# A change to a kernel

A Trainium2 kernel in raw Bass. Each change is traced through the code before it is run; then its result is given, and at the end why.

## The inputs

From the reference program:

~~~python
kernel_name = 'mk_adaln_ffn_d2_seqx_r8_7a10b1'
~~~

The reference program's inputs, by name, type and shape:

~~~text
x: float32 [128, 32, 128]
cond_8: float32 [128, 8]
L0_cond_W_base: float32 [128, 128]
L0_cond_b_base: float32 [128]
L0_cond_As: float32 [8, 16, 128]
L0_cond_Bs: float32 [8, 128, 16]
L0_ffn_weight: float32 [128, 128]
L0_ffn_gamma: float32 [128]
L0_ffn_beta: float32 [128]
L1_cond_skill_gate: float32 [8, 128, 512]
L1_cond_skill_up: float32 [8, 128, 512]
L1_cond_skill_down: float32 [8, 512, 128]
L1_cond_shared_gate: float32 [128, 512]
L1_cond_shared_up: float32 [128, 512]
L1_cond_shared_down: float32 [512, 128]
L1_ffn_w_gate: float32 [384, 128]
L1_ffn_w_up: float32 [384, 128]
L1_ffn_w_down: float32 [128, 384]
~~~

## The kernel

This version passes the check below. Parts that the changes do not touch are left out, as marked.

~~~python
from contextlib import ExitStack
import concourse.bass as bass
from concourse import mybir
F32 = mybir.dt.float32
F32R = mybir.dt.float32r
BF16 = mybir.dt.bfloat16
I32 = mybir.dt.int32
I16 = mybir.dt.int16
U16 = mybir.dt.uint16
U32 = mybir.dt.uint32
ALU = mybir.AluOpType
ACT = mybir.ActivationFunctionType
X = mybir.AxisListType.X
XY = mybir.AxisListType.XY
ADD, SUB, MUL = ALU.add, ALU.subtract, ALU.mult
T = 32
E = 8
PT = 16
NT = 30
WIDE = 6
NARROW = 14
NM = WIDE + NARROW
NSLOT = PT * NT
XR = 4
DW = 136
RM = 12582912.0
J0 = 2
WRING = 5
class Waits:
    def __init__(self, e):
        self.e, self.passed = e, {}
    def wait_ge(self, sem, n):
        if n > self.passed.get(sem.name, 0):
            self.e.wait_ge(sem, n)
            self.passed[sem.name] = n
def program(nc, x, cond, Wb, bb, As, Bs, fw, gamma, beta, sg, su, sd, hg, hu, hd, wg, wu, wd, out):
    ctx = ExitStack()
    with ctx:
        base = 16512
        off = [base]
        def at(name, shape, dt, o=None):
            n = 2 if dt in (BF16, I16, U16) else 4
            for d in shape[1:]:
                n *= d
            n = (n + 31) // 32 * 32
            if o is None:
                o = off[0]
                off[0] += n
            assert o + n <= 229344, (name, o + n)
            return nc.alloc_sbuf_tensor_at(name, shape, dt, offset=o)
        def sem(name):
            return ctx.enter_context(nc.semaphore(name))
        ps = ctx.enter_context(nc.psum_tensor("ps", [128, 4096], F32))
        bank = [ps[:, 512 * i:512 * i + 512] for i in range(8)]
        X1 = at("X1", [128, T, 128], F32)
        WT = at("WT", [128, 2, 2, 512], F32R, base)
        identF = at("identF", [128, 128], F32)
        WQ = at("WQ", [128, 9, 128], F32)
        S = at("S", [128, 192], F32)
# ... lines 60 to 64 left out
        WD = at("WD", [128, 2, E * 512], F32R)
        Wr = at("Wr", [128, 3, 2, 2, 512], F32R)
        RX = off[0]
        XT = at("XT", [128, 2, T, 128], F32R)
        C = at("C", [128, T * DW], F32)
        RH = off[0]
# ... lines 71 to 74 left out
        RQ = off[0]
        xg = at("xg", [128, XR, 2, PT * T], F32R)
        off[0] = RQ + 24576
        tern = at("tern", [128, 128], BF16)
        RS = off[0]
        SHh = [at(f"SHh{m}", [128, 512], F32R) for m in range(2)]
        SHl = [at(f"SHl{m}", [128, 512], F32R) for m in range(2)]
        SD = at("SD", [128, 2, 512], F32R)
        WFh = at("WFh", [128, 6, 128], F32R)
        WFl = at("WFl", [128, 6, 128], F32R)
        WFd = at("WFd", [128, 3, 128], F32)
        colI = at("colI", [1, NSLOT], I32)
        Wt = at("Wt", [128, NSLOT], F32)
# ... lines 88 to 95 left out
        xTh = at("xTh", [128, 3, 512], F32R)
# ... lines 97 to 108 left out
        ones = at("ones", [128, 128], F32)
        tri = at("tri", [128, 128], F32)
        ctr = at("ctr", [128, 128], F32)
        Pm = at("Pm", [128, NSLOT], F32)
        iof = at("iof", [128, NSLOT], F32)
        ioi = at("ioi", [128, NSLOT], I32)
        vint = at("vint", [128, NSLOT + 8], I32)
        vneg = at("vneg", [128, NSLOT], F32, off[0] - 4 * (NSLOT + 8))
        tmpQ = at("tmpQ", [128, NSLOT], F32, off[0] - 8 * NSLOT - 4 * 8)
        bcI = at("bcI", [128, 1], I32)
        bcF = at("bcF", [128, 1], F32)
        etF = at("etF", [1, 32], F32)
        ST = at("ST", [128, 2, 8], F32)
        KC = at("KC", [128, 8], F32)
# ... lines 123 to 125 left out
        WbTh = at("WbTh", [128, 128], F32R)
# ... lines 127 to 129 left out
        BT = at("BT", [128, 128], F32)
        w2T = at("w2T", [128, 128], F32)
        grow = at("grow", [1, 3, 128], F32)
        KS = at("KS", [128, 4, 2, 12], F32)
        RT = at("RT", [128, 8, 8], F32)
# ... lines 135 to 141 left out
        xnT = at("xnT", [128, T * 128], F32, RQ)
# ... lines 143 to 146 left out
        U = at("U", [128, 3, 4096], F32, R1 + 49152)
        G = at("G", [128, 3, 4096], F32, RH)
        tS = at("tS", [128, 4, 1024], F32, R1)
        U_i = at("U_i", [128, 3, 4096], I16, R1)
        UA = at("UA", [128, 12, 1024], I16, R1 + 16384)
# ... lines 152 to 155 left out
        xscr = nc.dram_tensor("xscr", (128, T * 128), F32, kind="Internal").ap()
        wscr = nc.dram_tensor("wscr", (E * 128, 2048), F32, kind="Internal").ap()
# ... lines 158 to 168 left out
        p_xt, p_wt, p_rows, p_hid, p_z, p_var, p_rst, p_route, p_w2 = (
            sem(n) for n in ("p_xt", "p_wt", "p_rows", "p_hid", "p_z", "p_var", "p_rst", "p_route", "p_w2"))
        a_exp, a_xh, a_wt, a_rows, a_sq, a_zg, a_beta, a_whi = (
            sem(n) for n in ("a_exp", "a_xh", "a_wt", "a_rows", "a_sq", "a_zg", "a_beta", "a_whi"))
        d_xl, d_wt, d_rows, d_hid, d_var, d_xn, d_mx1 = (
            sem(n) for n in ("d_xl", "d_wt", "d_rows", "d_hid", "d_var", "d_xn", "d_mx1"))
        d_rt, d_w2, d_hot, d_absw, d_place, d_parts, d_tern, d_ord, d_et = (
            sem(n) for n in ("d_rt", "d_w2", "d_hot", "d_absw", "d_place", "d_parts", "d_tern", "d_ord", "d_et"))
        k_tab, d_tab, p_tab, d_sel = sem("k_tab"), sem("d_tab"), sem("p_tab"), sem("d_sel")
        k_whi, k_wlo, k_rst = sem("k_whi"), sem("k_wlo"), sem("k_rst")
        d_col, p_max, d_top, d_inv = sem("d_col"), sem("p_max"), sem("d_top"), sem("d_inv")
        d_sc = sem("d_sc")
# ... lines 181 to 187 left out
        d_bits, k_zero, p_wf, a_wf, d_wf, d_mxc = (
            sem(n) for n in ("d_bits", "k_zero", "p_wf", "a_wf", "d_wf", "d_mxc"))
        a_ci, k_ci, k_xch, k_cf, k_xcl, d_xcl = (
            sem(n) for n in ("a_ci", "k_ci", "k_xch", "k_cf", "k_xcl", "d_xcl"))
# ... lines 192 to 197 left out
        QSC, XSC, XIV, XPQ = 1, 2, 3, 4
        GSC, GIV, GIX, GPQ, GPR, USC, UIV, UIX = range(5, 13)
        YSC, YIV, YIX, OUS, OUR, OSC, ORC, OIX = range(13, 21)
        RMC, ONE = S4[:, 36:37], S4[0:1, 40:41]
        A0, A1, AZ, AV, AR = (bank[0], bank[1]), bank[2], bank[3], bank[4], (bank[5], bank[7])
        BG, BU, BY, BX = (bank[0], bank[1]), (bank[2], bank[3]), (bank[4], bank[5]), (bank[6], bank[7])
        NG, NR, HK = 2 * E, 2 * E + 3, 4 * J0
        IOTA, PART, TRI0, IDENT, TRI, CTR, HALVES, MEAN, NONE, PLACES = 3, 4, 5, 6, 7, 8, 9, 10, 11, 12
        SPLITS = (0, 2, 2, 1, 2, 1, 2, 1, 1, 2, 3, 2)
        NP = sum(SPLITS[:9])
        LARGEST = {10: 0, 12: 1, 14: 2, 18: 3, 22: 4, 26: 5, 32: 6, 33: 7}
        WDS = {0: (0,), 1: (1, 2), 2: (3,), 3: (4, 5), 4: (6,), 5: (7,)}
        WTURN = (20, 22, 24)
        SPAN = {"": slice(0, 512), "a": slice(0, 256), "b": slice(256, 512)}
        def stored(k):
            return 16 * len(range(k, NG, WRING))
        WHY = "made from the slots' rows alone"
        def on_pool(m):
            return m < 4 or (HK <= m <= 29 and m % 2 == 0)
        def low_at(m):
            return (k_shl if on_pool(m) else d_shl), sum(on_pool(x) == on_pool(m) for x in range(m + 1))
        def c_there(j):
            return (a_ci, j + 1) if j < 3 else (k_ci, j - 2)
        def c_low_there(j):
            return (k_xcl, j // 2 - 1) if j in (5, 7) else (d_xcl, (1, 2, 3, 4, 5, 0, 6)[j])
        def cols(j):
            return slice(512 * j, 512 * j + 512)
        def wide_c(A):
            return A.rearrange("p (t b) -> p t b", t=4)
        def group(j):
            return C[:, 4 * DW * j:4 * DW * (j + 1)].rearrange("p (t b) -> p t b", t=4)[:, :, 0:128]
        def spot(r):
            return C[:, bass.ds(r, T, step=DW)]
        def place(n):
            return (n if n < HK else n + 2) % 4
        def half(q, h):
            return slice(256 * (q % 2) + 128 * h, 256 * (q % 2) + 128 * h + 128)
        TILES = [16, 17, 0, 18, 19, 1, 20, 21, 2, 22, 23, 3, 24, 25, 4, 26, 27, 5, 28, 29]
        def size(i):
            return 16 if TILES[i] < 16 else 12
        def pair(s):
            return s % 2
        def rows(A, s, b=0):
            return A[:, 2 * b:2 * b + 2, 0:T * size(s // 2)]
        def x_half(a, j):
            return XT[:, a, 4 * j:4 * j + 4, :].rearrange("p t b -> p (t b)")
        Sb = S4[:, 0:36]
        w9 = WQ[:, :, :].rearrange("p k (q i) -> p (k q) i", i=32)
        def wide(c):
            return c.rearrange("p (q a) -> p q a", a=1).broadcast_to([128, 36, 32])
        SX, IX, SU, IU, SG_, IG, SGQ, S2, I2, S3, I3, SXQ, SGR, TMP, MXC, MXG, MXU, MX2, MX3, RC = range(44, 64)
        GM, UM, G2M, OM = 66, 78, 90, 104
        def col(k):
            return S[:, k:k + 1]
        def slot(s):
            return ps[:, 1024 * s:1024 * s + 1024]
        def sloti(s):
            return slot(s).bitcast(I32)
        def pc(p):
            return slice(1024 * p, 1024 * p + 1024)
        HALF = {"": slice(0, 1024), "a": slice(0, 512), "b": slice(512, 1024)}
        ORDER = [(q, jp) for jp in range(4) for q in range(3)]
        PIECE = [4 * q + jp for q, jp in ORDER]
        POOLED = (1, 3, 5, 7, 8, 10)
# ... lines 262 to 266 left out
        PE_ORDER = "u0 u1 gt gsp u2 u3 u4 u5 u6 u7 u8 u9 u10 u11 ut usp".split()
        ACT_ORDER = ("e0 e1 q0 e2 s0 e3 s3 e4 s1 e5 e6 q2 e7 e8 s2 e9 s5 q6 s7 e10 e11 s6 q4 q9 s4 s10 s9 A8 s8 A7 q11 A3 s11 A2 "
                     "A6 A0 A10 A4 A5 A9 A1 Q0 Q1 Q2 Q3 Q4 Q5 Q6 Q7 Q8 Q9 Q10 A11 Q11").split()
        DVE_ORDER = ("gtop gsc r2 r1 y0 r0 r4 m0 r5 r3 r6 r7 m1 r9 y2 r8 r10 m2 r11 um m5 utop y6 usc m3 y4 y9 m6 m9 m4 m10 "
                     "y11 m11 m7 m8").split()
        POOL_ORDER = ("q7 q1 q3 t0 q10 t3 t1 y1 q5 y3 t2 t5 y5 t7 q8 t6 y7 t4 t9 t10 t8 y10 t11 y8 "
                      "v0 v1 v2 v3 v4 v5 v6 v7 v8 v9 v10 v11").split()
        OF = {0: 2, 2: 3, 4: 3, 6: 2, 9: 1, 11: 3}
        def nth(order, step):
            return sum(k[0] == step[0] and k[1:2].isdigit() for k in order[:order.index(step) + 1])
        TAKEN = [int(k[1:]) for k in POOL_ORDER if k[0] == "t" and int(k[1:]) in POOLED]
        def pooled_nth(step):
            return sum(k[0] == step[0] and int(k[1:]) in POOLED for k in POOL_ORDER[:POOL_ORDER.index(step) + 1] if k[1:].isdigit())
        def runs(j):
            kinds = [4 * q + j // 2 in POOLED for q in range(3)]
            cuts = [q for q in range(3) if q == 0 or kinds[q] != kinds[q - 1]] + [3]
            return [(a_, b_, kinds[a_]) for a_, b_ in zip(cuts, cuts[1:])]
        def part(j, a_, b_):
            return ps[:, 1536 * (j % 2):1536 * (j % 2) + 1536].bitcast(I32).rearrange("p (q n) -> p q n", q=3)[:, :, 128 * a_:128 * b_]
        PARTS = [(0, 1, 2, 3, 4), (0, 2, 4), (0, 2, 4)] + 5 * [(0, 4)]
        OPARTS = [sum(len(x) - 1 for x in PARTS[:j + 1]) for j in range(8)]
        def o_part(j, t):
            return (OPARTS[j - 1] if j else 0) + sum(x <= t for x in PARTS[j][:-1])
        def home(j, t):
            return bank[0 if (j, t // 2) == (7, 1) else 6 + j % 2]
        block = ctx.enter_context(nc.Block())
        @block.tensor
        def _(e):
            w = Waits(e)
            def turn(o_, i_):
                return e.transpose(o_, i_, identF[:, :])
            def mm(o_, l, r, start=True, stop=True):
                return e.matmul(o_, l, r, start=start, stop=stop, skip_group_check=True)
            def busy(k, B, w_, x_):
                for _ in range(k):
                    mm(B, w_, x_)
            def turn_max(k, B, src):
                w.wait_ge(d_col, k + 1)
                turn(B[0:1, 0:128], src).then_inc(p_max, 1)
            def spread_max(k, B):
                w.wait_ge(d_top, k + 1)
                mm(B[:, 128:129], ONE.broadcast_to([1, 128]), S4[0:1, 41 + k:42 + k]).then_inc(p_max, 1)
# ... lines 309 to 313 left out
            def hidden(i):
                b = i % 3
                w.wait_ge(a_xh, i + 1)
                w.wait_ge(d_wt, 1)
                if i >= 1:
                    w.wait_ge(d_hid, i)
                mm(A1, AsTh[:, :], xTh[:, b, :], True, False)
                mm(A1, AsTl[:, :], xTh[:, b, :], False, False)
                w.wait_ge(d_xl, i + 1)
                mm(A1, AsTh[:, :], xTl[:, b, :], False, True).then_inc(p_hid, 1)
            def turns(i):
                w.wait_ge(s_x[0 if i == 0 else (i + 2) // 2], 16)
                if i >= 2:
                    w.wait_ge(d_xl, i - 1)
                for t in range(4):
                    last = turn(A0[i % 2][:, 128 * t:128 * t + 128], X1[:, 4 * i + t, :])
                last.then_inc(p_xt, 1)
            for n in range(12):
# ... lines 332 to 389 left out
                if 0 <= i < 8:
# ... lines 391 to 393 left out
                    if i >= 1:
                        w.wait_ge(d_var, i)
                    for t in range(4):
                        last = mm(AV[:, t:t + 1], sq[:, i % 2, 128 * t:128 * t + 128], KC[:, 4:5])
                    last.then_inc(p_var, 1)
                i = n - 3
                if 0 <= i < 8:
                    w.wait_ge(k_rst, i + 1)
                    w.wait_ge(d_rows, 3)
                    if i >= 2:
                        w.wait_ge(d_xn, i - 1)
                    for t in range(4):
                        B = A0[1] if i == 7 and t >= 2 else AR[i % 2]
# ... lines 407 to 409 left out
                    last.then_inc(p_rst, 1)
            w.wait_ge(d_tab, 1)
            w.wait_ge(d_var, 8)
            mm(bank[4][0:1, 0:NSLOT], ones[:, 0:1], tmpQ[:, :]).then_inc(p_tab, 1)
            w.wait_ge(a_zg, 8)
            w.wait_ge(d_sel, 2)
            mm(bank[3][:, 0:NSLOT], ones[:, :], tmpP[:, :], True, False)
            mm(bank[3][:, 0:NSLOT], ones[:, :], iof[:, :], False, True).then_inc(p_tab, 1)
            busy(4, bank[2], WbTh[:, :], xTh[:, 0, :])
            turn_max(0, bank[6], S[:, 180:181])
            busy(1, bank[2], WbTh[:, :], xTh[:, 0, :])
            spread_max(0, bank[6])
            def shared_up(n):
                j, q, b = n // 4, n % 4, n % 2
                ws = slice(128 * q, 128 * q + 128)
                w.wait_ge(d_xt, j + 1)
                w.wait_ge(k_wlo, NR - 1)
                if n >= 2:
                    w.wait_ge(a_sg, n - 1)
                if n == 1:
                    w.wait_ge(d_tab, 3)
                mm(BG[b], SHh[0][:, ws], x_half(0, j), True, False)
                mm(BG[b], SHl[0][:, ws], x_half(0, j), False, False)
                mm(BG[b], SHh[0][:, ws], x_half(1, j), False, True).then_inc(p_sg, 1)
                if n >= 2:
                    w.wait_ge(d_sh, n - 1)
                mm(BU[b], SHh[1][:, ws], x_half(0, j), True, False)
                mm(BU[b], SHl[1][:, ws], x_half(0, j), False, False)
                mm(BU[b], SHh[1][:, ws], x_half(1, j), False, True).then_inc(p_su, 1)
            def shared_down(m):
                j, q = m // 4, m % 4
# ... lines 441 to 489 left out
            def down(s):
                i, h = divmod(s, 2)
                n = T * size(i)
                Z = BY[i % 2][:, 0:n]
# ... lines 494 to 613 left out
                busy(k, *wx)
            turn_max(5, bank[7], col(MX3))
            spread_max(5, bank[7])
            busy(8, *wx)
            w.wait_ge(a_wf, 3)
            for j in range(8):
                if j >= 2:
# ... lines 621 to 631 left out
        def _(e):
            w = Waits(e)
            def cp(o_, i_):
                return e.tensor_copy(o_, i_)
            def tt(o_, a, b, op):
                return e.tensor_tensor(o_, a, b, op)
            def ts(o_, a, s1, s2, op0, op1=ALU.bypass):
                return e.tensor_scalar(o_, a, s1, s2, op0, op1)
            def stt(o_, a, s, b, op0, op1):
                return e.scalar_tensor_tensor(out=o_, in0=a, scalar=s, in1=b, op0=op0, op1=op1)
            def red(o_, i_, op, absv=False):
                return e.tensor_reduce(o_, i_, X, op, apply_absolute_value=absv)
            def low(o_, a, hi):
                return tt(o_, a, hi.bitcast(F32), SUB)
            def top(k, B):
                w.wait_ge(p_max, 2 * k + 1)
                red(S4[0:1, 41 + k:42 + k], B[0:1, 0:128], ALU.max).then_inc(d_top, 1)
            routed = 0
            def step(ins):
                nonlocal routed
                ins.then_inc(d_rt, 1)
                routed += 1
                return routed
# ... lines 655 to 670 left out
            def narrow(i):
                b = i % 3
                w.wait_ge(a_xh, i + 1)
                if i >= 3:
                    w.wait_ge(p_z, i - 2)
                low(xTl[:, b, :], A0[i % 2], xTh[:, b, :]).then_inc(d_xl, 1)
            def hidden(i):
                w.wait_ge(p_hid, i + 1)
                w.wait_ge(d_w2, 2)
                if i >= 2:
                    w.wait_ge(p_z, i - 1)
                tt(hs[:, i % 2, :].rearrange("p (t b) -> p t b", t=4), A1.rearrange("p (t b) -> p t b", t=4),
                   w2T[:, :].rearrange("p (a b) -> p a b", a=1).broadcast_to([128, 4, 128]), MUL).then_inc(d_hid, 1)
            def scaled(i):
                if 0 <= i < 8:
                    for h in "ab" if i == 7 else ("",):
                        w.wait_ge(p_rst, i + 1 + (h == "b"))
                        w.wait_ge(a_zg, i + 1)
                        tt(xnT[:, cols(i)][:, SPAN[h]], (A0[1] if h == "b" else AR[i % 2])[:, SPAN[h]], xnT[:, cols(i)][:, SPAN[h]], MUL).then_inc(d_xn, 1)
            def after(*counts):
                w.wait_ge(d_rt, max(counts))
            KA, KB = KS[:, 3, 0, 4:12], KS[:, 3, 1, 4:12]
            for n in range(12):
# ... lines 694 to 763 left out
                if n == 7:
                    w.wait_ge(k_const, PART)
                    cp(bcF[:, :], bcI[:, :]).then_inc(d_place, 1)
                    after(n_tmp)
                    n_tmp = step(ts(tmpP[:, :], iof[:, :], S[:, 42:43], None, ALU.is_equal))
                    after(n_tmp)
                    stt(Pm[:, :], iof[:, :], S[:, 43:44], tmpP[:, :], ALU.is_equal, ADD).then_inc(d_place, 1)
                if n == 8:
                    w.wait_ge(d_parts, 1)
                    n_ = step(tt(tsc[:, :], tpos[:, :], fwr[:, :], MUL))
                    w.wait_ge(d_rt, n_)
                    red(S[:, 47:48], tsc[:, :], ADD).then_inc(d_parts, 1)
                    w.wait_ge(d_place, 2)
                    ts(tmpP[:, :], iof[:, :], S[:, 42:43], S[:, 38:39], ALU.is_equal, MUL).then_inc(d_sel, 1)
                if n == 9:
                    w.wait_ge(d_sel, 1)
                    after(n_et)
                    ts(iof[:, :], iof[:, :], S[:, 43:44], S[:, 39:40], ALU.is_equal, MUL).then_inc(d_sel, 1)
                    w.wait_ge(p_route, 3)
                    cp(ordI[:, :], bank[6][0:1, 0:NSLOT]).then_inc(d_ord, 1)
                if n == 10:
                    w.wait_ge(k_tab, 1)
                    stt(tmpQ[:, :], vneg[:, :], bcF[:, :], Pm[:, :], ADD, MUL).then_inc(d_tab, 1)
                if 2 <= n and n - 1 < 8:
                    hidden(n - 1)
                if n == 2:
                    w.wait_ge(a_rows, 2)
                    w.wait_ge(d_rows, 1)
                    tt(KC[:, 6:7], KC[:, 5:6], S[:, 8:9], MUL).then_inc(d_rows, 1)
                    w.wait_ge(p_route, 1)
                    step(cp(S[:, 72:80], bank[6][:, 0:8]))
                    n_all = step(cp(S[:, 80:88], bank[6][:, 8:16]))
                    n_ = step(ts(S[:, 88:96], bank[6][:, 8:16], 1.0 / 16, 15.0 / 32, MUL, ADD))
                    w.wait_ge(s_fw, 16)
                    red(S[:, 10:11], fwr[:, :], ADD, True).then_inc(d_absw, 1)
                    w.wait_ge(d_rt, n_)
                    n_c = step(ts(S[:, 88:96], S[:, 88:96], RM, RM, ADD, SUB))
                    w.wait_ge(d_rt, n_c)
                    n_ = step(stt(S[:, 96:104], S[:, 88:96], 16.0, S[:, 80:88], MUL, SUB))
                    w.wait_ge(d_rt, n_)
                    n_ = step(ts(S[:, 96:104], S[:, 96:104], 0.25, -0.375, MUL, ADD))
                i = n - 4
                if 0 <= i < 8:
                    for h in "ab" if i == 7 else ("",):
                        w.wait_ge(a_beta, i + 1 + (h == "b"))
                        m = 183 if h == "b" else 184 + i
                        red(S[:, m:m + 1], xnT[:, cols(i)][:, SPAN[h]], ALU.max, True).then_inc(d_mx1, 1)
                i = n - 2
                if 0 <= i < 8:
                    w.wait_ge(p_var, i + 1)
                    if i >= 2:
                        w.wait_ge(k_rst, i - 1)
                    ts(ST[:, i % 2, 0:4], AV[:, 0:4], 1.0, 1e-5, MUL, ADD).then_inc(d_var, 1)
                scaled(n - 3)
                if n == 4:
                    w.wait_ge(p_route, 2)
                    n_ = step(ts(S[:, 44:45], bank[6][:, 16:17], 0.7 / 16384, None, MUL))
                    n_4 = step(tt(etC[:, 0:16, :], iof[0:1, 0:16].rearrange("p (t a) -> p t a", a=1).broadcast_to([1, 16, 7]),
# ... lines 822 to 839 left out
                if n == 7:
# ... lines 841 to 843 left out
                    after(n_)
                    red(S[:, 46:47], tsc[:, :], ADD).then_inc(d_parts, 1)
                if n == 8:
                    after(n_5, n_7)
# ... lines 848 to 853 left out
                    after(n_et)
                    step(ts(etI[:, 0, 0:NT + 1], etF[:, 0:NT + 1], 512.0, None, MUL))
                    ts(etI[:, 1, 0:NT], etF[:, 0:NT], 128.0, None, MUL).then_inc(d_et, 1)
                if n == 10:
                    w.wait_ge(p_route, 4)
                    n_ = step(ts(S[:, 140:141], bank[6][:, 18:19], 1.0, None, ALU.max))
                    cp(tern[:, :], bank[6][:, 384:512]).then_inc(d_tern, 1)
                    after(n_)
                    n_ = step(e.reciprocal(S[:, 141:142], S[:, 140:141]))
                    after(n_)
                    n_alpha = step(tt(S[:, 142:143], S[:, 141:142], bank[6][:, 19:20], MUL))
            w.wait_ge(d_mx1, 9)
            red(S[:, 180:181], S[:, 183:192], ALU.max).then_inc(d_col, 1)
            top(0, bank[6])
            w.wait_ge(p_tab, 1)
            tt(colI[:, :], bank[4][0:1, 0:NSLOT], vneg[0:1, :], SUB).then_inc(d_tab, 1)
            w.wait_ge(p_max, 2)
            n_ = step(ts(S[:, 182:183], bank[6][:, 128:129], 1e-8, 1.0 / 127, ALU.max, MUL))
            w.wait_ge(d_rt, n_)
            e.reciprocal(S[:, 183:184], S[:, 182:183]).then_inc(d_inv, 1)
            w.wait_ge(d_rt, n_alpha)
            ts(S[:, 180:181], S[:, 182:183], S[:, 142:143], None, MUL).then_inc(d_sc, 1)
            def shared_hidden(n):
                w.wait_ge(p_su, n + 1)
                w.wait_ge(a_sg, n + 1)
                if 4 <= n < HK:
                    w.wait_ge(*low_at(n - 4))
                if n >= HK + 4:
                    w.wait_ge(*low_at(n - 4))
                tt(HbS[:, place(n), :], Gb[:, n % 2, :], BU[n % 2], MUL).then_inc(d_sh, 1)
            def shared_low(m):
                w.wait_ge(a_shh, m + 1)
                low(Hl[:, m % 4, :], HbS[:, place(m), :], Hh[:, m % 4, :]).then_inc(d_shl, 1)
            for j in range(12):
                if j < 8:
                    w.wait_ge(a_q, j + 1)
                    ts(qT[:, cols(j)], xnT[:, cols(j)], RM, None, SUB).then_inc(d_q, 1)
                if 1 <= j < 9:
                    xj = X1w[:, cols(j - 1)]
                    w.wait_ge(p_q, j)
                    w.wait_ge(d_sc, QSC)
                    stt(xj, bank[5 + (j - 1) % 3], S[:, 180:181], xj, MUL, ADD).then_inc(d_x1, 1)
                if 2 <= j < 10:
                    i = j - 2
                    w.wait_ge(a_xt, i + 1)
                    if i >= 2:
                        w.wait_ge(k_wlo, min(NG - 1 + i, NR))
                    low(x_half(1, i), bank[5 + i % 3], x_half(0, i)).then_inc(d_xt, 1)
                if j == 0:
                    w.wait_ge(p_tab, 2)
                    cp(Wt[:, :], bank[3][:, 0:NSLOT]).then_inc(d_tab, 1)
                n = j - 3
                if 0 <= n < HK:
                    if n == 0:
# ... lines 908 to 912 left out
            w.wait_ge(s_wq, 48)
            e.tensor_reduce(Sb, w9, X, ALU.max, apply_absolute_value=True).then_inc(d_bits, 1)
            w.wait_ge(d_bits, 1)
            ts(Sb, Sb, 1.0 / 7.0, 1e-12, MUL, ALU.max).then_inc(d_bits, 1)
            w.wait_ge(d_bits, 2)
            e.reciprocal(S[:, 104:140], Sb).then_inc(d_bits, 1)
            w.wait_ge(d_bits, 3)
            tt(w9, w9, wide(S[:, 104:140]), MUL).then_inc(d_bits, 1)
            w.wait_ge(d_bits, 4)
            ts(WQ[:, :, :], WQ[:, :, :], RM, RM, ADD, SUB).then_inc(d_bits, 1)
            w.wait_ge(d_et, 1)
            tiles = e.value_load(etI[0:1, 0, NT:NT + 1], min_val=0, max_val=NT * 512)
            def hidden_of(s):
                w.wait_ge(p_eu, s + 1)
                if s:
                    w.wait_ge(d_ehl, s)
                w.wait_ge(a_eg, s + 1)
                tt(rows(HbS, s), rows(Gb, s), ps[:, 1024:2048].rearrange("p (u n) -> p u n", u=2)[:, :, 0:T * size(s // 2)], MUL).then_inc(d_eh, 1)
            def low_of(s):
                w.wait_ge(a_ehh, s + 1)
                low(rows(Hl, s, pair(s)), rows(HbS, s), rows(Hh, s, pair(s))).then_inc(d_ehl, 1)
            def places(i, h):
                n = size(i) - 8 if h else 8
                t = PT * TILES[i] + 8 * h
                w.wait_ge(d_tab, 3)
                return nc.values_load_multi_w_load_instructions(
                    colI[0:1, t:t + n], engines=(mybir.EngineType.DVE,), min_val=0, max_val=DW - 1, skip_runtime_bounds_check_because=WHY)[1]
            def scatter(i, h, at_):
                n = size(i) // 2
                t = PT * TILES[i] + n * h
                w.wait_ge(p_ed, 2 * i + 2)
                w.wait_ge(s_zero, 16)
                w.wait_ge(a_sy, J0)
                if i or h:
                    w.wait_ge(d_ey, 2 * i + h)
                for s in range(n):
                    c = spot(at_[n * h + s])
                    last = stt(c, BY[i % 2][:, T * (n * h + s):T * (n * h + s) + T], Wt[:, t + s:t + s + 1], c, MUL, ADD)
                last.then_inc(d_ey, 1)
# ... lines 952 to 1001 left out
            for n in range(HK, 34):
                if HK + 2 <= n < 32:
                    shared_hidden(n)
                if HK + 1 < n <= 32 and not on_pool(n - 1):
                    shared_low(n - 1)
                if n == 16:
                    w.wait_ge(d_bits, 5)
                    tt(w9, w9, wide(Sb), MUL).then_inc(d_bits, 1)
                if n >= HK + 2:
                    j, q = (n - 2) // 4, (n - 2) % 4
# ... lines 1012 to 1015 left out
                if n in WTURN[:2]:
                    g_ = WTURN.index(n)
                    w.wait_ge(a_wf, g_ + 1)
                    low(WFl[:, 3 * g_:3 * g_ + 3, :].rearrange("p k c -> p (k c)"), BX[0][:, 0:384],
                        WFh[:, 3 * g_:3 * g_ + 3, :].rearrange("p k c -> p (k c)")).then_inc(d_wf, 1)
                if n in LARGEST:
                    j = LARGEST[n]
                    w.wait_ge(*((d_sy, j - 1) if j >= J0 else (d_ey, 2 * NM)))
                    e.tensor_reduce(S[:, 184 + j:185 + j], group(j), XY, ALU.max, apply_absolute_value=True).then_inc(d_mxc, 1)
            w.wait_ge(d_mxc, 8)
            red(col(TMP), S[:, 184:192], ALU.max).then_inc(d_col, 1)
            top(1, bank[7])
            w.wait_ge(p_max, 4)
            ts(col(SX), bank[7][:, 128:129], 1.0 / 32767, 1e-12, MUL, ALU.max).then_inc(d_sc, 1)
            w.wait_ge(d_sc, XSC)
            e.reciprocal(col(IX), col(SX)).then_inc(d_sc, 1)
            ts(col(SXQ), col(SX), 1.0 / 32767, None, MUL).then_inc(d_sc, 1)
            def c_low(j):
                w.wait_ge(*c_there(j))
                w.wait_ge(k_xch, j + 1)
                low(XCl[:, cols(j)], C_i[:, cols(j)], XCh[:, cols(j)]).then_inc(d_xcl, 1)
            def largest(k, D, m, there):
                p = PIECE[k]
                w.wait_ge(there, k + 1)
                return red(S[:, m + p:m + p + 1], D[:, pc(p)], ALU.max, True)
            def scale(sc, iv, mx, k):
                w.wait_ge(d_sc, XPQ)
                ts(col(sc), mx, col(SXQ), 1e-12, MUL, ALU.max).then_inc(d_sc, 1)
                w.wait_ge(d_sc, k)
                e.reciprocal(col(iv), col(sc)).then_inc(d_sc, 1)
                w.wait_ge(d_sc, k + 1)
                tt(col(iv), col(iv), col(SX), MUL).then_inc(d_sc, 1)
# ... lines 1048 to 1060 left out
            for step_ in DVE_ORDER:
# ... lines 1062 to 1085 left out
                else:
# ... lines 1087 to 1089 left out
                    else:
                        w.wait_ge(d_y, nth(DVE_ORDER, f"y{p}"))
                    red(S[:, G2M + p:G2M + p + 1], (Gi if p in POOLED else Gf)[:, pc(p)], ALU.max, True).then_inc(d_my, 1)
            w.wait_ge(d_my, 12)
            red(col(MX2), S[:, G2M:G2M + 12], ALU.max).then_inc(d_col, 1)
            top(4, bank[7])
            w.wait_ge(p_max, 10)
            w.wait_ge(d_sc, GPR)
            ts(col(S2), bank[7][:, 128:129], col(SGR), 1e-12, MUL, ALU.max).then_inc(d_sc, 1)
            w.wait_ge(d_sc, YSC)
            e.reciprocal(col(I2), col(S2)).then_inc(d_sc, 1)
            w.wait_ge(d_sc, YIV)
            ts(col(I2), col(I2), col(SGQ), None, MUL).then_inc(d_sc, 1)
            w.wait_ge(d_sc, USC)
            tt(col(I3), col(S2), col(SU), MUL).then_inc(d_sc, 1)
            w.wait_ge(d_sc, OUS)
            ts(col(SGR), col(I3), 1.0 / 32767, None, MUL).then_inc(d_sc, 1)
            def product(p, h, m):
                w.wait_ge(a_yq, p + 1 + (h != "a"))
                return e.tensor_tensor_reduce(
                    out=unread[:, p % 2, HALF[h]], in0=sloti(p % 3)[:, HALF[h]], in1=UA[:, p, HALF[h]], scale=1.0, scalar=0.0,
                    op0=MUL, op1=ALU.max, accum_out=S[:, m:m + 1])
# ... lines 1112 to 1118 left out
            w.wait_ge(d_o, 13)
            red(col(MX3), S[:, OM - 1:OM + 12], ALU.max).then_inc(d_col, 1)
            top(5, bank[7])
            w.wait_ge(p_max, 12)
            w.wait_ge(d_sc, OUR)
            ts(col(S3), bank[7][:, 128:129], col(SGR), 1e-12, MUL, ALU.max).then_inc(d_sc, 1)
            w.wait_ge(d_sc, OSC)
            e.reciprocal(col(RC), col(S3)).then_inc(d_sc, 1)
            w.wait_ge(d_sc, ORC)
            tt(col(I3), col(I3), col(RC), MUL).then_inc(d_sc, 1)
            for n in range(10):
                if n < 8:
# ... lines 1131 to 1145 left out
        def _(e):
            w = Waits(e)
            def do(o_, i_, func=ACT.Copy, **kw):
                return e.activation(o_, i_, func, **kw)
# ... lines 1150 to 1158 left out
            def down_high(k):
                w.wait_ge(s_wd[k], 16)
                do(WD[:, 0, cols(k)], wdr[:, k, :]).then_inc(a_wdh, 1)
# ... lines 1162 to 1201 left out
            def shared_gelu(n):
                w.wait_ge(p_sg, n + 1)
                if n >= 2:
                    w.wait_ge(d_sh, n - 1)
                do(Gb[:, n % 2, :], BG[n % 2], ACT.Gelu_apprx_tanh).then_inc(a_sg, 1)
            def shared_high(m):
                w.wait_ge(d_sh, m + 1)
                if 4 <= m < HK or m >= HK + 4:
                    w.wait_ge(p_sd, m - 3)
                do(Hh[:, m % 4, :], HbS[:, place(m), :]).then_inc(a_shh, 1)
            def shared_sum(m):
                w.wait_ge(p_sd, m + 1)
                w.wait_ge(s_zero, 16)
                do(group(m // 4), wide_c(BY[0])).then_inc(a_sy, 1)
            def round_xn(j):
                w.wait_ge(d_inv, 1)
                do(xnT[:, cols(j)], xnT[:, cols(j)], ACT.Identity, scale=S[:, 183:184], bias=RMC).then_inc(a_q, 1)
            round_xn(0)
            round_xn(1)
            for j in range(12):
                if j < 6:
                    round_xn(j + 2)
                if 1 <= j < 9:
                    i = j - 1
                    w.wait_ge(p_x1t, i + 1)
                    do(x_half(0, i), bank[5 + i % 3]).then_inc(a_xt, 1)
# ... lines 1228 to 1241 left out
            def gelu_of(s):
                w.wait_ge(p_eg, s + 1)
                w.wait_ge(*((d_eh, s) if s else (d_sh, HK)))
                do(rows(Gb, s), ps[:, 0:1024].rearrange("p (u n) -> p u n", u=2)[:, :, 0:T * size(s // 2)], ACT.Gelu_apprx_tanh).then_inc(a_eg, 1)
            def high_of(s):
                w.wait_ge(d_eh, s + 1)
                w.wait_ge(*((p_ed, s - 1) if s >= 2 else (p_sd, 2 * s + 6)))
                do(rows(Hh, s, pair(s)), rows(HbS, s)).then_inc(a_ehh, 1)
            def down_weights(i):
                at_ = nc.values_load_multi_w_load_instructions(
                    etI[0:1, 0, TILES[i]:TILES[i] + 1], engines=(mybir.EngineType.Activation,), min_val=0, max_val=7 * 512,
                    skip_runtime_bounds_check_because=WHY)[1][0]
                if i < 2:
                    w.wait_ge(p_x1t, 4 * i + 4)
                    w.wait_ge(s_xs[i], 64)
                    w.wait_ge(a_wdh, E)
                    w.wait_ge(k_wdl, E)
                else:
                    w.wait_ge(p_ed, 2 * i - 2)
                do(WT[:, i % 2, :, :], WD[:, :, bass.ds(at_, 512)]).then_inc(a_wt2, 1)
# ... lines 1262 to 1304 left out
                    do(to.rearrange("p k c -> p (k c)"), BX[0][:, 0:384]).then_inc(a_wf, 1)
            do(S[:, 11:12], S[:, 13:14], ACT.Sigmoid)
            w.wait_ge(d_sc, XIV)
            for j in range(3):
                do(wide_c(C_i[:, cols(j)]), group(j), ACT.Identity, scale=col(IX)).then_inc(a_ci, 1)
            for k in range(11):
                w.wait_ge(p_g, k + 1)
# ... lines 1312 to 1315 left out
            for step in ACT_ORDER:
# ... lines 1317 to 1320 left out
                elif kind == "q":
                    before = {0: (a_g, 11), 2: (a_g, 13), 9: (a_u, 12)}
                    after = {4: 2, 6: 0, 11: 4}
                    w.wait_ge(d_sc, GIX)
                    w.wait_ge(*(before[p] if p in before else (d_y, nth(DVE_ORDER, f"y{after[p]}"))))
                    do(sloti(OF[p]), Gf[:, pc(p)], ACT.Identity, scale=col(IG)).then_inc(a_gq, 1)
                elif kind == "s":
# ... lines 1328 to 1353 left out
        def _(e):
            w = Waits(e)
            def ts(o_, a, s1, s2, op0=MUL, op1=ADD):
                return e.tensor_scalar(o_, a, s1, s2, op0, op1)
            def low(o_, a, hi):
                return e.tensor_tensor(o_, a, hi.bitcast(F32), SUB)
# ... lines 1360 to 1376 left out
            for n in range(12):
                i = n - 2
                if 0 <= i < 8:
                    w.wait_ge(d_var, i + 1)
                    w.wait_ge(k_const, HALVES)
                    if i >= 2:
                        w.wait_ge(p_rst, i - 1)
                    e.tensor_tensor(ST[:, i % 2, 4:8], ST[:, i % 2, 0:4], KC[:, 0:4], ALU.pow).then_inc(k_rst, 1)
                if n == 0:
                    w.wait_ge(k_const, PLACES)
                    ts(vneg[:, :], vint[:, 0:NSLOT], -1.0, 0.0).then_inc(k_tab, 1)
                for _ in range(SPLITS[n]):
                    hi, lo = ((wst[:, split % WRING, 0, :], wst[:, split % WRING, 1, :]) if split < NG else
# ... lines 1390 to 1400 left out
            def down_low(k):
                w.wait_ge(a_wdh, k + 1)
                low(WD[:, 1, cols(k)], wdr[:, k, :], WD[:, 0, cols(k)]).then_inc(k_wdl, 1)
            w.wait_ge(k_wlo, NR)
            w.wait_ge(d_tab, 3)
            w.wait_ge(p_tab, 2)
            e.memset(C[:, 0:8 * DW], 0.0).then_inc(k_zero, 1)
            def shared_low(m):
                w.wait_ge(a_shh, m + 1)
                low(Hl[:, m % 4, :], HbS[:, place(m), :], Hh[:, m % 4, :]).then_inc(k_shl, 1)
# ... lines 1411 to 1439 left out
                    shared_low(m)
            w.wait_ge(d_sc, XIV)
            for j in range(8):
                if j >= 3:
                    ts(wide_c(C_i[:, cols(j)]), group(j), col(IX), 0.0).then_inc(k_ci, 1)
                ts(wide_c(XCh[:, cols(j)]), group(j), col(IX), 0.0).then_inc(k_xch, 1)
                if j in (5, 7):
                    w.wait_ge(k_ci, j - 2)
                    w.wait_ge(k_xch, j + 1)
                    ts(group(j), wide_c(C_i[:, cols(j)]), 1.0, 0.0).then_inc(k_cf, 1)
                    w.wait_ge(k_cf, j // 2 - 1)
                    low(wide_c(XCl[:, cols(j)]), group(j), wide_c(XCh[:, cols(j)])).then_inc(k_xcl, 1)
            w.wait_ge(d_xcl, 6)
            e.memset(t32[:, :, :], 0)
# ... lines 1454 to 1489 left out
            def input_part(k):
                a_, b_ = ((0, 4), (4, 8), (8, 16), (16, 24), (24, 32))[k]
                e.dma_start(X1[:, a_:b_, :], x[:, a_:b_, :]).then_inc(s_x[k], 16)
# ... lines 1493 to 1496 left out
            def staged(n):
                if n < NG:
                    e.dma_start(stg[:, n % 8, :], (sg, su)[n % 2][n // 2]).then_inc(s_stg[n % 8], 16)
                elif n < NR - 1:
                    e.dma_start(stg[:, n % 8, :], (hg, hu)[n - NG]).then_inc(s_stg[n % 8], 16)
                else:
                    e.dma_start(stg[:, n % 8, :].rearrange("p (c h) -> p c h", c=4),
                                hd.rearrange("(c p) h -> p c h", p=128)).then_inc(s_stg[n % 8], 16)
# ... lines 1505 to 1524 left out
            def load_tile(i, done):
                w.wait_ge(d_et, 1)
                row = e.value_load(etI[0:1, 1, TILES[i]:TILES[i] + 1], min_val=0, max_val=7 * 128)
                for k in range(WRING):
                    w.wait_ge(s_wst[k], stored(k))
                if i in (0, 1):
                    w.wait_ge(k_wdl, 4 * i + 4)
                if i >= 3:
                    w.wait_ge(p_eu, 2 * i - 4)
                e.dma_start(Wr[:, i % 3, :, :, :].bitcast(F32).rearrange("p m a h -> p (m a h)"),
                            wscr[bass.ds(row, 128), :]).then_inc(done, 16)
# ... lines 1536 to 1564 left out
_INS = ['x', 'cond_8', 'L0_cond_W_base', 'L0_cond_b_base', 'L0_cond_As', 'L0_cond_Bs', 'L0_ffn_weight', 'L0_ffn_gamma',
        'L0_ffn_beta', 'L1_cond_skill_gate', 'L1_cond_skill_up', 'L1_cond_skill_down', 'L1_cond_shared_gate',
        'L1_cond_shared_up', 'L1_cond_shared_down', 'L1_ffn_w_gate', 'L1_ffn_w_up', 'L1_ffn_w_down']
def kernel(**inputs):
# ... lines 1569 to 1574 left out
    for name in _INS:
        a = _np.ascontiguousarray(inputs[name])
        arrays[f"in_{name}_dram"] = a
        args.append(nc.dram_tensor(f"in_{name}_dram", a.shape, _mybir.dt.from_np(a.dtype), kind="ExternalInput").ap())
    args.append(nc.dram_tensor("out_0_dram", (128, 32, 128), _mybir.dt.float32, kind="ExternalOutput").ap())
# ... lines 1580 to 1583 left out
~~~

## The check

Each version is built for the chip and then run in the instruction-level simulator with its race detector on. The run must end, and the outputs must be finite and agree with the reference within bounds. A version can fail by a data race, a semaphore race, a deadlock, NaN or inf, wrong values, a read of memory that it has not written, or a refusal by the build. The simulator fills memory that was never written with NaN and refuses most reads of bytes that still belong to an earlier tile. The race detector takes semaphore waits and drains, with what follows from them, as order. Queue order serves between TensorE's matmuls and transposes, except in the row-tile case below; on another engine it does not order a compute instruction's write after an earlier compute instruction's read, whatever the distance. It also counts as data races, when nothing orders them, two engines on one PSUM bank and 32-partition quadrant, reads included; two matmuls from different row tiles of one tiling mode into one bank and quadrant; and two Pool instructions in which different Q7 cores both read or both write the same 16 partitions, the cores being counted from each operand's start partition. A wait on an engine's compute instruction covers its earlier compute instructions. Most reads of SBUF or PSUM bytes last written under another tensor's name are refused, padding included.

## Change 1, to the kernel above

~~~diff
--- before.py
+++ after.py
@@ -174,7 +174,7 @@
             sem(n) for n in ("d_xl", "d_wt", "d_rows", "d_hid", "d_var", "d_xn", "d_mx1"))
         d_rt, d_w2, d_hot, d_absw, d_place, d_parts, d_tern, d_ord, d_et = (
             sem(n) for n in ("d_rt", "d_w2", "d_hot", "d_absw", "d_place", "d_parts", "d_tern", "d_ord", "d_et"))
-        k_tab, d_tab, p_tab, d_sel = sem("k_tab"), sem("d_tab"), sem("p_tab"), sem("d_sel")
+        k_tab, d_tab, p_tab, d_sel, a_tab = sem("k_tab"), sem("d_tab"), sem("p_tab"), sem("d_sel"), sem("a_tab")
         k_whi, k_wlo, k_rst = sem("k_whi"), sem("k_wlo"), sem("k_rst")
         d_col, p_max, d_top, d_inv = sem("d_col"), sem("p_max"), sem("d_top"), sem("d_inv")
         d_sc = sem("d_sc")
@@ -217,7 +217,7 @@
         def low_at(m):
             return (k_shl if on_pool(m) else d_shl), sum(on_pool(x) == on_pool(m) for x in range(m + 1))
         def c_there(j):
-            return (a_ci, j + 1) if j < 3 else (k_ci, j - 2)
+            return (a_ci, j + 1) if j < 5 else (k_ci, j - 4)
         def c_low_there(j):
             return (k_xcl, j // 2 - 1) if j in (5, 7) else (d_xcl, (1, 2, 3, 4, 5, 0, 6)[j])
         def cols(j):
@@ -414,11 +414,10 @@
             w.wait_ge(a_zg, 8)
             w.wait_ge(d_sel, 2)
             mm(bank[3][:, 0:NSLOT], ones[:, :], tmpP[:, :], True, False)
-            mm(bank[3][:, 0:NSLOT], ones[:, :], iof[:, :], False, True).then_inc(p_tab, 1)
-            busy(4, bank[2], WbTh[:, :], xTh[:, 0, :])
             turn_max(0, bank[6], S[:, 180:181])
             busy(1, bank[2], WbTh[:, :], xTh[:, 0, :])
             spread_max(0, bank[6])
+            mm(bank[3][:, 0:NSLOT], ones[:, :], iof[:, :], False, True).then_inc(p_tab, 1)
             def shared_up(n):
                 j, q, b = n // 4, n % 4, n % 2
                 ws = slice(128 * q, 128 * q + 128)
@@ -427,7 +426,8 @@
                 if n >= 2:
                     w.wait_ge(a_sg, n - 1)
                 if n == 1:
-                    w.wait_ge(d_tab, 3)
+                    w.wait_ge(d_tab, 2)
+                    w.wait_ge(a_tab, 1)
                 mm(BG[b], SHh[0][:, ws], x_half(0, j), True, False)
                 mm(BG[b], SHl[0][:, ws], x_half(0, j), False, False)
                 mm(BG[b], SHh[0][:, ws], x_half(1, j), False, True).then_inc(p_sg, 1)
@@ -614,7 +614,9 @@
                 busy(k, *wx)
             turn_max(5, bank[7], col(MX3))
             spread_max(5, bank[7])
-            busy(8, *wx)
+            busy(4, *wx)
+            for k in range(16):
+                mm(bank[6][:, 0:128], WFh[:, k % 6, :], WFh[:, 0, :])
             w.wait_ge(a_wf, 3)
             for j in range(8):
                 if j >= 2:
@@ -687,6 +689,18 @@
                         w.wait_ge(p_rst, i + 1 + (h == "b"))
                         w.wait_ge(a_zg, i + 1)
                         tt(xnT[:, cols(i)][:, SPAN[h]], (A0[1] if h == "b" else AR[i % 2])[:, SPAN[h]], xnT[:, cols(i)][:, SPAN[h]], MUL).then_inc(d_xn, 1)
+            def largest_xn(i):
+                if 0 <= i < 8:
+                    for h in "ab" if i == 7 else ("",):
+                        w.wait_ge(a_beta, i + 1 + (h == "b"))
+                        m = 183 if h == "b" else 184 + i
+                        red(S[:, m:m + 1], xnT[:, cols(i)][:, SPAN[h]], ALU.max, True).then_inc(d_mx1, 1)
+            def variance(i):
+                if 0 <= i < 8:
+                    w.wait_ge(p_var, i + 1)
+                    if i >= 2:
+                        w.wait_ge(k_rst, i - 1)
+                    ts(ST[:, i % 2, 0:4], AV[:, 0:4], 1.0, 1e-5, MUL, ADD).then_inc(d_var, 1)
             def after(*counts):
                 w.wait_ge(d_rt, max(counts))
             KA, KB = KS[:, 3, 0, 4:12], KS[:, 3, 1, 4:12]
@@ -781,9 +795,6 @@
                     ts(iof[:, :], iof[:, :], S[:, 43:44], S[:, 39:40], ALU.is_equal, MUL).then_inc(d_sel, 1)
                     w.wait_ge(p_route, 3)
                     cp(ordI[:, :], bank[6][0:1, 0:NSLOT]).then_inc(d_ord, 1)
-                if n == 10:
-                    w.wait_ge(k_tab, 1)
-                    stt(tmpQ[:, :], vneg[:, :], bcF[:, :], Pm[:, :], ADD, MUL).then_inc(d_tab, 1)
                 if 2 <= n and n - 1 < 8:
                     hidden(n - 1)
                 if n == 2:
@@ -802,19 +813,17 @@
                     n_ = step(stt(S[:, 96:104], S[:, 88:96], 16.0, S[:, 80:88], MUL, SUB))
                     w.wait_ge(d_rt, n_)
                     n_ = step(ts(S[:, 96:104], S[:, 96:104], 0.25, -0.375, MUL, ADD))
-                i = n - 4
-                if 0 <= i < 8:
-                    for h in "ab" if i == 7 else ("",):
-                        w.wait_ge(a_beta, i + 1 + (h == "b"))
-                        m = 183 if h == "b" else 184 + i
-                        red(S[:, m:m + 1], xnT[:, cols(i)][:, SPAN[h]], ALU.max, True).then_inc(d_mx1, 1)
-                i = n - 2
-                if 0 <= i < 8:
-                    w.wait_ge(p_var, i + 1)
-                    if i >= 2:
-                        w.wait_ge(k_rst, i - 1)
-                    ts(ST[:, i % 2, 0:4], AV[:, 0:4], 1.0, 1e-5, MUL, ADD).then_inc(d_var, 1)
-                scaled(n - 3)
+                if n < 8:
+                    largest_xn(n - 4)
+                    variance(n - 2)
+                    scaled(n - 3)
+                else:
+                    variance(n - 2)
+                    if n == 9:
+                        w.wait_ge(k_tab, 1)
+                        stt(tmpQ[:, :], vneg[:, :], bcF[:, :], Pm[:, :], ADD, MUL).then_inc(d_tab, 1)
+                    scaled(n - 3)
+                    largest_xn(n - 4)
                 if n == 4:
                     w.wait_ge(p_route, 2)
                     n_ = step(ts(S[:, 44:45], bank[6][:, 16:17], 0.7 / 16384, None, MUL))
@@ -854,25 +863,24 @@
                     after(n_et)
                     step(ts(etI[:, 0, 0:NT + 1], etF[:, 0:NT + 1], 512.0, None, MUL))
                     ts(etI[:, 1, 0:NT], etF[:, 0:NT], 128.0, None, MUL).then_inc(d_et, 1)
-                if n == 10:
-                    w.wait_ge(p_route, 4)
-                    n_ = step(ts(S[:, 140:141], bank[6][:, 18:19], 1.0, None, ALU.max))
-                    cp(tern[:, :], bank[6][:, 384:512]).then_inc(d_tern, 1)
-                    after(n_)
-                    n_ = step(e.reciprocal(S[:, 141:142], S[:, 140:141]))
-                    after(n_)
-                    n_alpha = step(tt(S[:, 142:143], S[:, 141:142], bank[6][:, 19:20], MUL))
             w.wait_ge(d_mx1, 9)
             red(S[:, 180:181], S[:, 183:192], ALU.max).then_inc(d_col, 1)
+            w.wait_ge(p_route, 4)
+            n_ = step(ts(S[:, 140:141], bank[6][:, 18:19], 1.0, None, ALU.max))
+            cp(tern[:, :], bank[6][:, 384:512]).then_inc(d_tern, 1)
             top(0, bank[6])
-            w.wait_ge(p_tab, 1)
-            tt(colI[:, :], bank[4][0:1, 0:NSLOT], vneg[0:1, :], SUB).then_inc(d_tab, 1)
+            after(n_)
+            n_ = step(e.reciprocal(S[:, 141:142], S[:, 140:141]))
+            after(n_)
+            n_alpha = step(tt(S[:, 142:143], S[:, 141:142], bank[6][:, 19:20], MUL))
             w.wait_ge(p_max, 2)
             n_ = step(ts(S[:, 182:183], bank[6][:, 128:129], 1e-8, 1.0 / 127, ALU.max, MUL))
             w.wait_ge(d_rt, n_)
             e.reciprocal(S[:, 183:184], S[:, 182:183]).then_inc(d_inv, 1)
             w.wait_ge(d_rt, n_alpha)
             ts(S[:, 180:181], S[:, 182:183], S[:, 142:143], None, MUL).then_inc(d_sc, 1)
+            w.wait_ge(p_tab, 1)
+            tt(colI[:, :], bank[4][0:1, 0:NSLOT], vneg[0:1, :], SUB).then_inc(d_tab, 1)
             def shared_hidden(n):
                 w.wait_ge(p_su, n + 1)
                 w.wait_ge(a_sg, n + 1)
@@ -899,9 +907,6 @@
                     if i >= 2:
                         w.wait_ge(k_wlo, min(NG - 1 + i, NR))
                     low(x_half(1, i), bank[5 + i % 3], x_half(0, i)).then_inc(d_xt, 1)
-                if j == 0:
-                    w.wait_ge(p_tab, 2)
-                    cp(Wt[:, :], bank[3][:, 0:NSLOT]).then_inc(d_tab, 1)
                 n = j - 3
                 if 0 <= n < HK:
                     if n == 0:
@@ -916,10 +921,6 @@
             ts(Sb, Sb, 1.0 / 7.0, 1e-12, MUL, ALU.max).then_inc(d_bits, 1)
             w.wait_ge(d_bits, 2)
             e.reciprocal(S[:, 104:140], Sb).then_inc(d_bits, 1)
-            w.wait_ge(d_bits, 3)
-            tt(w9, w9, wide(S[:, 104:140]), MUL).then_inc(d_bits, 1)
-            w.wait_ge(d_bits, 4)
-            ts(WQ[:, :, :], WQ[:, :, :], RM, RM, ADD, SUB).then_inc(d_bits, 1)
             w.wait_ge(d_et, 1)
             tiles = e.value_load(etI[0:1, 0, NT:NT + 1], min_val=0, max_val=NT * 512)
             def hidden_of(s):
@@ -934,7 +935,8 @@
             def places(i, h):
                 n = size(i) - 8 if h else 8
                 t = PT * TILES[i] + 8 * h
-                w.wait_ge(d_tab, 3)
+                w.wait_ge(d_tab, 2)
+                w.wait_ge(a_tab, 1)
                 return nc.values_load_multi_w_load_instructions(
                     colI[0:1, t:t + n], engines=(mybir.EngineType.DVE,), min_val=0, max_val=DW - 1, skip_runtime_bounds_check_because=WHY)[1]
             def scatter(i, h, at_):
@@ -1004,6 +1006,12 @@
                     shared_hidden(n)
                 if HK + 1 < n <= 32 and not on_pool(n - 1):
                     shared_low(n - 1)
+                if n == 12:
+                    w.wait_ge(d_bits, 3)
+                    tt(w9, w9, wide(S[:, 104:140]), MUL).then_inc(d_bits, 1)
+                if n == 14:
+                    w.wait_ge(d_bits, 4)
+                    ts(WQ[:, :, :], WQ[:, :, :], RM, RM, ADD, SUB).then_inc(d_bits, 1)
                 if n == 16:
                     w.wait_ge(d_bits, 5)
                     tt(w9, w9, wide(Sb), MUL).then_inc(d_bits, 1)
@@ -1101,7 +1109,7 @@
             w.wait_ge(d_sc, YIV)
             ts(col(I2), col(I2), col(SGQ), None, MUL).then_inc(d_sc, 1)
             w.wait_ge(d_sc, USC)
-            tt(col(I3), col(S2), col(SU), MUL).then_inc(d_sc, 1)
+            ts(col(I3), col(S2), col(SU), None, MUL).then_inc(d_sc, 1)
             w.wait_ge(d_sc, OUS)
             ts(col(SGR), col(I3), 1.0 / 32767, None, MUL).then_inc(d_sc, 1)
             def product(p, h, m):
@@ -1221,6 +1229,9 @@
             for j in range(12):
                 if j < 6:
                     round_xn(j + 2)
+                if j == 1:
+                    w.wait_ge(p_tab, 2)
+                    do(Wt[:, :], bank[3][:, 0:NSLOT]).then_inc(a_tab, 1)
                 if 1 <= j < 9:
                     i = j - 1
                     w.wait_ge(p_x1t, i + 1)
@@ -1305,7 +1316,7 @@
                     do(to.rearrange("p k c -> p (k c)"), BX[0][:, 0:384]).then_inc(a_wf, 1)
             do(S[:, 11:12], S[:, 13:14], ACT.Sigmoid)
             w.wait_ge(d_sc, XIV)
-            for j in range(3):
+            for j in range(5):
                 do(wide_c(C_i[:, cols(j)]), group(j), ACT.Identity, scale=col(IX)).then_inc(a_ci, 1)
             for k in range(11):
                 w.wait_ge(p_g, k + 1)
@@ -1402,7 +1413,7 @@
                 w.wait_ge(a_wdh, k + 1)
                 low(WD[:, 1, cols(k)], wdr[:, k, :], WD[:, 0, cols(k)]).then_inc(k_wdl, 1)
             w.wait_ge(k_wlo, NR)
-            w.wait_ge(d_tab, 3)
+            w.wait_ge(d_tab, 2)
             w.wait_ge(p_tab, 2)
             e.memset(C[:, 0:8 * DW], 0.0).then_inc(k_zero, 1)
             def shared_low(m):
@@ -1440,11 +1451,11 @@
                     shared_low(m)
             w.wait_ge(d_sc, XIV)
             for j in range(8):
-                if j >= 3:
+                if j >= 5:
                     ts(wide_c(C_i[:, cols(j)]), group(j), col(IX), 0.0).then_inc(k_ci, 1)
                 ts(wide_c(XCh[:, cols(j)]), group(j), col(IX), 0.0).then_inc(k_xch, 1)
                 if j in (5, 7):
-                    w.wait_ge(k_ci, j - 2)
+                    w.wait_ge(k_ci, j - 4)
                     w.wait_ge(k_xch, j + 1)
                     ts(group(j), wide_c(C_i[:, cols(j)]), 1.0, 0.0).then_inc(k_cf, 1)
                     w.wait_ge(k_cf, j // 2 - 1)
~~~

### Trace

1. The diff, hunk by hunk.
- New semaphore `a_tab`.
- `c_there`: C_i pieces 0-4 come from ScalarE, 5-7 from Pool.
- PE: the second bank[3] matmul moves behind `turn_max(0, bank[6], ...)` and `spread_max(0, bank[6])`; `busy(4, ...)` goes.
- `shared_up(1)`: `d_tab` 3 becomes `d_tab` 2 plus `a_tab` 1.
- PE tail: 4 busy matmuls plus 16 into bank[6][:, 0:128] from WFh.
- VectorE: helpers `largest_xn` and `variance`; from n = 8 the order changes; tmpQ moves from n = 10 to n = 9.
- VectorE: the bank[6] reads of columns 18, 19 and 384:512 move from n = 10 to after the `d_col` increment; the colI subtraction moves later.
- Wt copy: VectorE to ScalarE at j = 1, `a_tab`.
- WQ steps (`d_bits` 4, 5) move to n = 12 and 14.
- `places`: new waits. I3: `tt` becomes `ts`.
- ScalarE C_i loop is 5 long; Pool's starts at 5 and waits `k_ci` j-4. Pool's memset of C waits `d_tab` 2.

2. `c_there` and C_i. ScalarE raises `a_ci` to 5 for j = 0..4. Pool writes j = 5, 6, 7 and raises `k_ci` to 3. `c_there(4)` gives (a_ci, 5), and `c_there(5)` gives (k_ci, 1). Pool at j = 5 waits `k_ci` 1, and at j = 7 waits 3; both equal the increments issued so far. Pool overwrites only groups 5 and 7, which ScalarE does not read. The counts agree.

3. bank[3]. Does the split accumulation survive? The first matmul has start=True on bank[3]; between it and the second come a transpose and matmuls into banks 6 and 2. The Trainium skill's PSUM page states that a first_mm clears bits only in its own 2 KiB bank, so bank[3] keeps its bits. The second matmul raises `p_tab` to 2. ScalarE waits for 2 before reading bank[3] into Wt, then raises `a_tab`. `shared_up(0)` uses banks 0 and 2; `shared_up(1)` uses banks 1 and 3 and waits `a_tab` 1 first. Closed.

4. Is there a cycle through `p_tab` 2? PE needs `d_col` 1 and `d_top` 1, both issued by VectorE before any `p_tab` wait. ScalarE at j = 1 has already needed `d_inv` 1, which follows `p_max` 2. VectorE's `p_tab` 1 comes from PE after `d_tab` 1, raised at n = 9. No cycle in the printed lines.

5. tmpQ at n = 9. Pm was waited for by `w.wait_ge(d_place, 2)` at n = 8, bcF with it, and vneg by `k_tab` 1. vint is 488*4 = 1952 bytes; vneg starts at its start, and tmpQ starts 3872 bytes below the end, so it covers exactly the 1920 bytes of ioi and does not meet vneg. PE writes bank[4] only after `d_tab` 1 and `d_var` 8; `variance(7)` is at n = 9, just ahead. Closed.

6. Reordered maxima. For n = 8..11 `largest_xn` handles i = 4..7 after `scaled(5..8)`. `scaled(7)` runs at n = 10 and `largest_xn(7)` at n = 11, so each maximum still follows its own `d_xn`. `d_mx1` reaches 7 + 2 = 9, as waited.

7. The moved bank[6] reads. The earlier code read bank[6][:, 18:19], [:, 384:512] and [:, 19:20] at n = 10, ahead of the reduction that raises `d_col`. PE's wait on `d_col` therefore covered them. The new VectorE order is:
 - `w.wait_ge(d_mx1, 9)`
 - `red(S[:, 180:181], ...).then_inc(d_col, 1)`
 - `w.wait_ge(p_route, 4)`
 - `ts(S[:, 140:141], bank[6][:, 18:19], ...)`
 - `cp(tern[:, :], bank[6][:, 384:512])`
 - `top(0, bank[6])`, waiting `p_max` 1.
 
 On PE, `turn_max(0, bank[6], ...)` waits only `d_col` 1 and then runs `turn(B[0:1, 0:128], src)`, a write of bank[6], partition 0, columns 0..127.

8. Does anything hold that transpose until the two reads end? PE's preceding waits are `d_tab` 1, `d_var` 8, `a_zg` 8 and `d_sel` 2, all raised before the `d_col` reduction. `d_top` and `d_tern` come after the reads, and `turn_max` waits on neither. Once `d_col` is 1, PE may write partition 0, column 18 while VectorE reads it. `p_route` 4 orders only the producing matmul before the read, not the read before the later transpose. The tern copy meets the same bank and quadrant 0 as well. The Trainium skill's PSUM page says that a TensorE write and a VectorE read of one bank and quadrant collide whatever the addresses, so disjoint columns 384:512 do not help.

9. The third read, `tt(S[:, 142:143], S[:, 141:142], bank[6][:, 19:20], MUL)`, now follows `top(0, bank[6])`. That call waits `p_max` 1, so the transpose has already replaced partition 0, column 19. The alpha of partition 0 is then built from a transposed maximum. In addition `top` raises `d_top`, which releases `spread_max(0, bank[6])`, writing bank[6][:, 128:129] on all four quadrants. The alpha read waits only for `d_rt` values and is not ordered with that write: a second unordered pair.

10. Could the left-out PE lines cure this? Those that precede the printed `turn_max` on PE are inside or before the n loop, and any wait there on `d_tern` would need the copy now placed after VectorE's loop, so such a wait is unlikely. The final alpha read cannot precede the transpose in any case.

11. Remaining places. colI reads bank[4] after `p_tab` 1 and raises `d_tab` to 2, which matches `places`, Pool and `shared_up(1)`. Wt readers in `places` take `a_tab` 1. Pool's memset also has `p_tab` 2, covering the tmpP and iof reads by PE. The WQ steps at n = 12, 14, 16 wait `d_bits` 3, 4, 5 in turn. I3 as a pointer-scalar multiply is legal, since col(SU) is [128, 1] fp32. The 16 tail matmuls use bank[6], the bank `home` uses for even j; the lines around the WFh copies are partly left out, with nothing printed against them.

12. Forecast. The bank[6] transpose against the moved VectorE reads has no ordering on any schedule and is the first thing a race detector meets. The replaced column 19 would also give wrong values in partition 0, but that shows only at the output comparison, later. A data race is the expected failure.

Verdict before the run: it fails with a data race (chance of passing: 3 in 100).

### Result

The version failed with a data race.

~~~text
PsumBankConflict: PSUM bank conflict (core 0): PE WRITE(ps) and the earlier DVE READ(ps) both use PSUM bank 6, partitions 0-31, and nothing orders them: the earlier instruction is DVE instruction #126 and engine PE is only synchronized with DVE instructions through #124.
Prior Instruction I-2606 : DVE TensorCopy out=[dt.bfloat16@tern_67_set:[[128, 128], [1, 128]]] in=[dt.float32@ps_set+3456:[[4096, 128], [1, 128]]]  update:S[d_tern]++1
Current Instruction I-410 :  PE Matmult wait:S[d_col]>=1 out=[dt.float32@ps_set+3072:[[4096, 1], [1, 128]]] in=[dt.float32@identF_51_set:[[128, 128], [1, 128]], dt.float32@S_53_set+180:[[192, 128], [1, 1]]] start_tensor_calc=True stop_tensor_calc=True is_transpose=True tile_size=(128, 32) tile_position=(0, 0)  update:S[p_max]++1
~~~

## Trying a fix

Step 8 found it, and step 9 its companion on column 19: the message's PE transpose I-410 needs only `d_col` 1, DVE #124, while `tern` copy I-2606, #126, reads bank 6. Moving maximum 0 to bank[7], drained before `d_col`, separates both pairs and keeps the overlap.

~~~diff
--- before.py
+++ after.py
@@ -415,7 +415,7 @@
             w.wait_ge(d_sel, 2)
             mm(bank[3][:, 0:NSLOT], ones[:, :], tmpP[:, :], True, False)
-            turn_max(0, bank[6], S[:, 180:181])
+            turn_max(0, bank[7], S[:, 180:181])
             busy(1, bank[2], WbTh[:, :], xTh[:, 0, :])
-            spread_max(0, bank[6])
+            spread_max(0, bank[7])
             mm(bank[3][:, 0:NSLOT], ones[:, :], iof[:, :], False, True).then_inc(p_tab, 1)
             def shared_up(n):
@@ -869,5 +869,5 @@
             n_ = step(ts(S[:, 140:141], bank[6][:, 18:19], 1.0, None, ALU.max))
             cp(tern[:, :], bank[6][:, 384:512]).then_inc(d_tern, 1)
-            top(0, bank[6])
+            top(0, bank[7])
             after(n_)
             n_ = step(e.reciprocal(S[:, 141:142], S[:, 140:141]))
@@ -875,5 +875,5 @@
             n_alpha = step(tt(S[:, 142:143], S[:, 141:142], bank[6][:, 19:20], MUL))
             w.wait_ge(p_max, 2)
-            n_ = step(ts(S[:, 182:183], bank[6][:, 128:129], 1e-8, 1.0 / 127, ALU.max, MUL))
+            n_ = step(ts(S[:, 182:183], bank[7][:, 128:129], 1e-8, 1.0 / 127, ALU.max, MUL))
             w.wait_ge(d_rt, n_)
             e.reciprocal(S[:, 183:184], S[:, 182:183]).then_inc(d_inv, 1)
~~~

`scaled` finishes its bank[7] reads before `d_col`, so the transpose finds that bank free, and column 19 of bank[6] survives for alpha. No count changes. The next writers of banks 6 and 7 are likely the left-out `p_q` matmuls, which need `d_q` and thus follow these reads. An unprinted bank[7] access in that gap, or a fault in the tail matmuls that the first stop hid, is the remaining risk and looks small. Chance of passing: 87 in 100.

The patched version passed the check.

The run confirms that moving maximum 0 and both its VectorE reads to bank[7] cures the fault in the simulator; the patched version was not run on a chip. No wait is added, and the overlap with the alpha chain is kept. That `p_q` makes the next writes to banks 6 and 7 was a guess at left-out lines, which the pass does not prove. No other printed place needs the same repair.

## Why change 1 failed

The rule comes from the message and from the Trainium skill's PSUM page: TensorE and VectorE may not use one bank and quadrant at once, even at disjoint columns. Before the change the three reads of bank 6 stood at n = 10, ahead of the `d_col` reduction, so PE's wait covered them. A run on a chip could go wrong: where the two accesses overlap in time, the page gives a collision error and wrong data.

The trace in hindsight. The forecast was right. Steps 7 and 8 decided it. One false step: step 11, "Wt readers in `places`". `places` loads `colI`; `Wt` is read in `scatter`, on the same engine that waited for `a_tab` in `places`. The conclusion stands. Step 9's further faults, the overwritten column 19 and the unordered `spread_max`, are absent from the patched version, whose transpose and broadcast no longer write bank 6; their wrong values were never reached by a run. The pass, in the simulator, also bears out the split bank 3 accumulation, `a_tab`, the C_i counts and the tail matmuls. Step 10 touched left-out PE lines, and step 11 left-out lines around the `WFh` copies, which ScalarE makes.

To carry over. When a PSUM access moves past the increment that releases another engine, check which of that engine's accesses to that bank and quadrant, reads included, no other wait orders after it, even at other columns.
